# Reworked start-up: issue queue of the second pair of x tiles, position of the column-vector copy on VectorE, and TensorE's warm-up and waits before the first transposes

A Trainium2 kernel in raw Bass, reviewed for correctness before it was run.

## The reference

~~~python
import numpy as np
import jax
import jax.numpy as jnp
def _softmax(x, axis=-1):
    return jax.nn.softmax(x, axis=axis)
def _gelu(x):
    return jax.nn.gelu(x, approximate=True)
def _silu(x):
    return jax.nn.silu(x)
def _sigmoid(x):
    return jax.nn.sigmoid(x)
def _layernorm(x, axis=-1, eps=1e-05):
    m = jnp.mean(x, axis=axis, keepdims=True)
    v = jnp.var(x, axis=axis, keepdims=True)
    return (x - m) / jnp.sqrt(v + eps)
def _scatter_add(tgt, idx, src, axis=0):
    return tgt.at[idx].add(src)
def _segment_sum(src, seg, n):
    return jax.ops.segment_sum(src, seg, n)
kernel_name = 'mk_flamingo_gated_d1_seqx_r2_8cf811'
def setup_inputs(seed: int=0):
    np.random.seed(seed)
    _w = jnp.asarray
    def _rec_inputs():
        import jax
        import jax.numpy as jnp
        _rk = jax.random.key(seed)
        x = -0.0005207 + 1.001 * jax.random.normal(jax.random.fold_in(_rk, 1), (2, 2048, 512), jnp.float32)
        _lenS = 2048 - jax.random.randint(jax.random.fold_in(_rk, 7), (2,), 0, max(1, 2048 // 4) + 1, jnp.int32)
        _lenS2 = 77 - jax.random.randint(jax.random.fold_in(_rk, 8), (2,), 0, max(1, 77 // 4) + 1, jnp.int32)
        _ctx_1024P = jax.random.normal(jax.random.fold_in(_rk, 12), (2, 16, 512), jnp.float32)
        _ctx_1024c = jax.random.dirichlet(jax.random.fold_in(_rk, 512), 0.3 * jnp.ones((16,), jnp.float32), (2, 77))
        _ctx_1024t = jnp.einsum('bsk,bkd->bsd', _ctx_1024c, _ctx_1024P)
        _ctx_1024t = _ctx_1024t * jax.lax.rsqrt(jnp.mean(jnp.square(_ctx_1024t)) + 1e-12) * 0.953939
        ctx_1024 = 0.00191187 + 0.999416 * (_ctx_1024t + 0.3 * jax.random.normal(jax.random.fold_in(_rk, 612), (2, 77, 512), jnp.float32))
        _validS = jnp.arange(2048)[None, :] < _lenS[:, None]
        _validS2 = jnp.arange(77)[None, :] < _lenS2[:, None]
        _causal = jnp.tril(jnp.ones((2048, 2048), dtype=bool))
        mask_BxS_ff1 = jnp.where(jnp.ones((2, 2048), dtype=bool), 1.0, 0.0).astype(jnp.float32)
        mask_BxS2_ik0 = jnp.where(jnp.broadcast_to(_validS2[:, :], (2, 77)), 0, 1).astype(jnp.int32)
        _g = jax.random.normal(jax.random.fold_in(_rk, 9001), (2, 1), jnp.float32)
        _g = jnp.sign(_g) * jnp.maximum(jnp.abs(_g), 1.0) + (_g == 0) * 1.0
        g_xattn = _g[0]
        g_ffn = _g[1]
        return (x, ctx_1024, mask_BxS_ff1, mask_BxS2_ik0, g_xattn, g_ffn)
    x, ctx_1024, mask_BxS_ff1, mask_BxS2_ik0, g_xattn, g_ffn = _rec_inputs()
    def _L0_xattn_setup():
        import jax, jax.numpy as jnp
        import numpy as np
        B, F, T, D = (8, 128, 32, 512)
        NEG = -1e+30
        key = jax.random.key(seed)
        ks = jax.random.split(key, 10)
        s = 1.0 / np.sqrt(D)
        return {'features': jax.random.normal(ks[0], (B, F, D), jnp.float32), 'masks': jnp.ones((B, F), jnp.float32), 'textual_features': jax.random.normal(ks[1], (B, T, D), jnp.float32), 'q_masks': jax.random.randint(ks[2], (B, T), 0, 2, jnp.int32), 'Ws': jax.random.normal(ks[3], (D, D), jnp.float32) * s, 'W': jax.random.normal(ks[4], (D, D), jnp.float32) * s, 'w': jax.random.normal(ks[5], (D, 1), jnp.float32) * s, 'b': jax.random.normal(ks[6], (1, D), jnp.float32) * s, 'Wcw': jax.random.normal(ks[7], (1, D), jnp.float32) * s, 'bcw': jnp.zeros((1,), jnp.float32), 'Wcb': jax.random.normal(ks[8], (1, D), jnp.float32) * s, 'bcb': jnp.zeros((1,), jnp.float32)}
    _L0_xattn_all = _L0_xattn_setup()
    _L0_xattn_in = {k: v for k, v in _L0_xattn_all.items() if k in ('Ws', 'W', 'w', 'b', 'Wcw', 'bcw', 'Wcb', 'bcb')}
    del _L0_xattn_all
    def _L0_ffn_setup():
        import jax, jax.numpy as jnp
        import numpy as np
        QMAX = 127.0
        def _ste_round(v):
            return v + jax.lax.stop_gradient(jnp.round(v) - v)
        def _act_fake_quant(x, clip_factor):
            scale = jax.nn.sigmoid(clip_factor) * jnp.max(jnp.abs(x)) / QMAX
            return jnp.clip(_ste_round(x / scale), -QMAX - 1.0, QMAX) * scale
        def _weight_fake_quant(w):
            scale = jnp.max(jnp.abs(w), axis=1, keepdims=True) / QMAX
            return jnp.clip(_ste_round(w / scale), -QMAX - 1.0, QMAX) * scale
        key = jax.random.key(seed)
        k1, k2, k3, k4 = jax.random.split(key, 4)
        B, S, H, I = (8, 4096, 512, 1408)
        return {'x': jax.random.normal(k1, (B, S, H), dtype=jnp.float32), 'clip_x': jnp.full((1,), 4.0, dtype=jnp.float32), 'clip_down': jnp.full((1,), 4.0, dtype=jnp.float32), 'w_gate': jax.random.normal(k2, (I, H), dtype=jnp.float32) * 0.02, 'w_up': jax.random.normal(k3, (I, H), dtype=jnp.float32) * 0.02, 'w_down': jax.random.normal(k4, (H, I), dtype=jnp.float32) * 0.02}
    _L0_ffn_all = _L0_ffn_setup()
    _L0_ffn_in = {k: v for k, v in _L0_ffn_all.items() if k in ('clip_x', 'clip_down', 'w_gate', 'w_up', 'w_down')}
    del _L0_ffn_all
    return {'x': x, 'ctx_1024': ctx_1024, 'mask_BxS_ff1': mask_BxS_ff1, 'mask_BxS2_ik0': mask_BxS2_ik0, 'g_xattn': g_xattn, 'g_ffn': g_ffn, 'L0_xattn_Ws': _L0_xattn_in['Ws'], 'L0_xattn_W': _L0_xattn_in['W'], 'L0_xattn_w': _L0_xattn_in['w'], 'L0_xattn_b': _L0_xattn_in['b'], 'L0_xattn_Wcw': _L0_xattn_in['Wcw'], 'L0_xattn_bcw': _L0_xattn_in['bcw'], 'L0_xattn_Wcb': _L0_xattn_in['Wcb'], 'L0_xattn_bcb': _L0_xattn_in['bcb'], 'L0_ffn_clip_x': _L0_ffn_in['clip_x'], 'L0_ffn_clip_down': _L0_ffn_in['clip_down'], 'L0_ffn_w_gate': _L0_ffn_in['w_gate'], 'L0_ffn_w_up': _L0_ffn_in['w_up'], 'L0_ffn_w_down': _L0_ffn_in['w_down']}
def reference(x, ctx_1024, mask_BxS_ff1, mask_BxS2_ik0, g_xattn, g_ffn, L0_xattn_Ws, L0_xattn_W, L0_xattn_w, L0_xattn_b, L0_xattn_Wcw, L0_xattn_bcw, L0_xattn_Wcb, L0_xattn_bcb, L0_ffn_clip_x, L0_ffn_clip_down, L0_ffn_w_gate, L0_ffn_w_up, L0_ffn_w_down):
    import jax
    import jax.numpy as jnp
    def _L0_xattn_ref(features, masks, textual_features, q_masks, Ws, W, w, b, Wcw, bcw, Wcb, bcb):
        import jax, jax.numpy as jnp
        import numpy as np
        B, F, T, D = (8, 128, 32, 512)
        NEG = -1e+30
        txt_proj = jnp.einsum('btd,de->bte', textual_features, Ws)
        feat_proj = jnp.einsum('bfd,de->bfe', features, W)
        h = jnp.tanh(txt_proj[:, None, :, :] + feat_proj[:, :, None, :] + b[None, None, :, :][..., 0, :])
        rho = jnp.einsum('bftd,d->bft', h, w[:, 0])
        qm = q_masks.astype(jnp.float32)
        rho = rho + (1.0 - qm)[:, None, :] * NEG
        att = jax.nn.softmax(rho, axis=-1)
        txt_h = jnp.einsum('bft,btd->bfd', att, textual_features)
        w_s = jnp.tanh(jnp.einsum('bfd,od->bfo', txt_h, Wcw) + bcw)
        b_s = jnp.tanh(jnp.einsum('bfd,od->bfo', txt_h, Wcb) + bcb)
        return w_s * features + b_s
    def _L0_ffn_ref(x, clip_x, clip_down, w_gate, w_up, w_down):
        import jax, jax.numpy as jnp
        import numpy as np
        QMAX = 127.0
        def _ste_round(v):
            return v + jax.lax.stop_gradient(jnp.round(v) - v)
        def _act_fake_quant(x, clip_factor):
            scale = jax.nn.sigmoid(clip_factor) * jnp.max(jnp.abs(x)) / QMAX
            return jnp.clip(_ste_round(x / scale), -QMAX - 1.0, QMAX) * scale
        def _weight_fake_quant(w):
            scale = jnp.max(jnp.abs(w), axis=1, keepdims=True) / QMAX
            return jnp.clip(_ste_round(w / scale), -QMAX - 1.0, QMAX) * scale
        xq = _act_fake_quant(x, clip_x[0])
        gate = jnp.einsum('bsh,ih->bsi', xq, _weight_fake_quant(w_gate))
        up = jnp.einsum('bsh,ih->bsi', xq, _weight_fake_quant(w_up))
        h = _act_fake_quant(jax.nn.silu(gate) * up, clip_down[0])
        return jnp.einsum('bsi,hi->bsh', h, _weight_fake_quant(w_down))
    x = x + jnp.tanh(g_xattn[0]) * _L0_xattn_ref(_layernorm(x, axis=-1), mask_BxS_ff1, ctx_1024, mask_BxS2_ik0, L0_xattn_Ws, L0_xattn_W, L0_xattn_w, L0_xattn_b, L0_xattn_Wcw, L0_xattn_bcw, L0_xattn_Wcb, L0_xattn_bcb)
    x = x + jnp.tanh(g_ffn[0]) * _L0_ffn_ref(_layernorm(x, axis=-1), L0_ffn_clip_x, L0_ffn_clip_down, L0_ffn_w_gate, L0_ffn_w_up, L0_ffn_w_down)
    return x
_drawn_inputs = setup_inputs
def setup_inputs(seed=0):
    import zlib
    import numpy as np
    out = dict(_drawn_inputs(seed))
    spreads = {}
    factors = {'L0_xattn_b': 8.0}
    for name, (base, spread) in spreads.items():
        noise = np.random.default_rng([zlib.crc32(name.encode()), seed]).standard_normal(out[name].shape)
        drawn = base * np.exp(spread * noise) if base else spread * noise
        out[name] = jnp.asarray(drawn.astype(out[name].dtype))
    for name, factor in factors.items():
        out[name] = (out[name] * factor).astype(out[name].dtype)
    return out
~~~

## The kernel before

This version passed the check below.

Parts that the change does not touch are left out, as marked.

~~~python
import concourse.bass as bass
from concourse import mybir
from contextlib import ExitStack
def flamingo_gated_block(nc, x, ctx_in, q_mask, g_xattn, g_ffn, Ws, W, w, b, Wcw, bcw, Wcb, bcb,
                         clip_x, clip_down, w_gate, w_up, w_down, out, h_spill):
    f32 = mybir.dt.float32
    bf16 = mybir.dt.bfloat16
    i32 = mybir.dt.int32
    i16 = mybir.dt.int16
    ALU = mybir.AluOpType
    ACT = mybir.ActivationFunctionType
    AX = mybir.AxisListType.X
    B, S, D = x.shape
    T = ctx_in.shape[1]
    I = w_gate.shape[0]
    P = 128
    TILES = B * S // P
    BT = S // P
    EC = D // P
    IC = I // P
    RB = B * S // 512
    BTL = 4
    SLOTS = 6
    SPILLED = RB - SLOTS
    NEG = -1e30
    PAD = -3e38
    EPS = 1e-5
    QMAX = 127.0
    MAGIC = 12582912.0
    XSLOT = 7
    HALVES = (slice(0, 256), slice(256, 512))
    FEW = 5
    STAGE = EC * T
    PIECES = 3 * STAGE
    PER_B, LAST = STAGE, 2 * STAGE
    WIDTH = (S, S - 512, 512)
    SLOT, NSLOT = 3 * S, 3
    UNITS = []
# ... lines 39 to 42 left out
    UNIT_OF = [u for u, (_, n, _) in enumerate(UNITS) for _ in range(n)]
    EARLY, FIRST = 9, 6
    KG = -(-T // 32)
    Q4 = 4
    JT = 4
    GB = -(-T // JT)
    assert S == Q4 * 512 and B == 2 and D == Q4 * P and T <= 32 * KG
    x_rows = x.rearrange("b s d -> (b s) d")
    out_rows = out.rearrange("b s d -> (b s) d")
    x_tiles = x_rows.rearrange("(t p) d -> p t d", p=P)
    stack = ExitStack()
    with stack:
        def sb(name, shape, dt=f32):
            return stack.enter_context(nc.sbuf_tensor(name, shape, dt))
        def sem(name):
            return stack.enter_context(nc.semaphore(name))
# ... lines 59 to 78 left out
        FIT = EC * I // D
        def x_first(i):
            return early[:, i * D:(i + 1) * D] if i < FIT else late[:, (i - FIT) * D:(i - FIT + 1) * D]
        aux = sb("aux", [P, 7680])
# ... lines 83 to 109 left out
        rows16 = sb("rows16", [4 * EC, P])
        cols16 = sb("cols16", [P, 4, EC])
        wcol, bcol, cwcol = cols16[:, 0, :], cols16[:, 1, :], cols16[:, 2:4, :]
        scal = sb("scal", [P, 6])
        tg = sb("tg", [P, 2])
# ... lines 115 to 142 left out
        ps = stack.enter_context(nc.psum_tensor("ps", [P, 8 * 512], f32))
# ... lines 144 to 147 left out
        LB = 7
        TB, FB, WB, AB, SOFTB = (3, 4), (5, 6), (7, 4), (2, 7, 7, 7), (3, 4, 3, 4)
        y_ready = sem("y_ready")
        out_stored = [sem(f"out_stored{k}") for k in range(3)]
        x_in = [sem(f"x_in{k}") for k in range(BT // 2)]
        xs_in = [sem(f"xs_in{k}") for k in range(4)]
        w_in = [sem(f"w_in{k}") for k in range(2)]
# ... lines 155 to 171 left out
        cols_in = sem("cols_in")
        cols_transposed = sem("cols_transposed")
        cols_ready = sem("cols_ready")
        pool_step = sem("pool_step")
        consts_ready = sem("consts_ready")
# ... lines 177 to 231 left out
        NC = len(cuts)
# ... lines 233 to 245 left out
        MAX0_AT = {12 + 4 * i: i for i in range(BT)}
        TEXT_AT = {8 + 8 * (e - 1): e for e in range(1, EC)}
        BIAS_AT = {later(at): e for at, e in TEXT_AT.items()}
        SPREAD_AT, CROW_AT, MASK_AT = 15, 27, 80
        STATS_AT = {84 + 4 * i: i for i in range(BT)}
        CHAIN_AT = {148 + 2 * k: k for k in range(2)}
        NORM_AT = {172 + 6 * i: i for i in range(BT)}
        MAX1_AT = {at + 2: i for at, i in NORM_AT.items()}
        COPY_AT = {later(at): i for at, i in NORM_AT.items()}
        FEATS, FEAT_AT = [], {}
        for ph in range(B * EC):
            turns = {3: (-17, -9, 2, 10), 5: (20, 30, 40, 50)}.get(ph, (10, 20, 30, 40))
            for part in range(Q4 if ph < EC + 2 else Q4 - 1):
                if ph:
                    for k in range(EC):
                        FEAT_AT[(ph - 1) * T + turns[part] + 2 * k] = len(FEATS), k
                FEATS.append((ph // EC, ph % EC, part, ph % 2, part * 512))
        for k in range(2):
            for i in range(EC):
                FEAT_AT[(B * EC - 1) * T + 10 + 12 * k + 2 * i] = len(FEATS), i
            FEATS.append((1, 2 + k, Q4 - 1, 0, k * 512))
        LAST_FEAT = ((0, 3 * 512), (1, 3 * 512), (0, 0), (0, 512))
        FEAT_COPY_AT = {max(later(at), T * (FEATS[f][1] - 1)): f
                        for at, (f, k) in FEAT_AT.items() if k == EC - 1}
        def feats_before(p):
            if p >= LAST:
                return len(FEATS)
            return sum(bt * EC + e < p // T + 1 for bt, e, part, _, _ in FEATS[:-2])
        JOBS = [("gu", i) for i in range(IC)] + [("d", i) for i in range(EC)]
        NJOB = len(JOBS)
        JOB_AT = (59, 75, 91, 107, 123, 179, 204, 229, 262, 276, 290, 400, 430, 460, 490)
        QUANT_AT = {at + k: (job, k) for job, at in enumerate(JOB_AT) for k in range(4)}
        WT_AT = {at + 4 + h: (job, h) for job, at in enumerate(JOB_AT) for h in range(2)}
        WCOPY_AT = {later(at + 5): job for job, at in enumerate(JOB_AT)}
        WT_BYTES = [16 if kind == "d" else 32 for kind, _ in JOBS]
        RHO_AT = {PER_B + 9 + 6 * k: (0, k) for k in range(KG)}
        RHO_AT.update({LAST + 30 + 4 * k: (1, k) for k in range(KG)})
        TSCORE_AT = {PER_B + at: (0, c) for c, at in enumerate((18, 22, 40, 46))}
        TSCORE_AT.update({LAST + at: (1, c) for c, at in enumerate((46, 52, 100, 112))})
        SHIFT_AT = {PER_B + at: (0, c) for c, at in enumerate((32, 37, 54, 60))}
        SHIFT_AT.update({LAST + at: (1, c) for c, at in enumerate((84, 96, 140, 152))})
        EXP_AFTER = {UNIT_OF[at] + 1: bt for at, (bt, c) in SHIFT_AT.items() if c == Q4 - 1}
        SUMS_AT = {PER_B + at: (0, c) for c, at in enumerate((80, 88, 96, 104))}
        SUMS_AT.update({LAST + at: (1, c) for c, at in enumerate((180, 204, 228, 252))})
        ROWQ = (Q4, Q4 - 1)
        MSTD_AT, SD_AT = 520, 530
        def store_out(sp, n):
            rb, j = order2[n // 4], n % 4
            sp.wait_ge(y_ready, n + 1)
            sp.dma_start(out_rows[(4 * rb + j) * P:(4 * rb + j + 1) * P, :], y[:, n % 3, :])\
              .then_inc(out_stored[n % 3], 16)
        @block.sync
        def _(sp):
            def x_pair(g):
                for i in (2 * g, 2 * g + 1):
                    sp.dma_start(x_first(i), x_rows[i * P:(i + 1) * P, :]).then_inc(x_in[g], 16)
            x_pair(0)
            x_pair(1)
            sp.dma_start(w_sb[:, :, 0:P], W.rearrange("(k p) e -> p k e", p=P)[:, :, 0:P]).then_inc(w_in[0], 16)
            sp.dma_start(ws_sb[:, :, 0:P], Ws.rearrange("(k p) e -> p k e", p=P)[:, :, 0:P]).then_inc(ws_in[0], 16)
            for g in range(2, BT // 2):
                x_pair(g)
            sp.dma_start(ws_sb[:, :, P:D], Ws.rearrange("(k p) e -> p k e", p=P)[:, :, P:D]).then_inc(ws_in[1], 16)
            sp.dma_start(w_sb[:, :, P:D], W.rearrange("(k p) e -> p k e", p=P)[:, :, P:D]).then_inc(w_in[1], 16)
            def x_again(n):
                i = n % BT
                sp.dma_start(xs[:, i % 4, :], x_rows[(BT + i) * P:(BT + i + 1) * P, :]).then_inc(xs_in[i % 4], 16)
            def weight_in(job):
                kind, row = JOBS[job]
                if kind == "d":
                    sp.dma_start(wstage[:, :], w_down[row * P:(row + 1) * P, :]).then_inc(wt_in, 16)
                else:
                    sp.dma_start(wstage[:, 0:D], w_gate[row * P:(row + 1) * P, :]).then_inc(wt_in, 16)
                    sp.dma_start(wstage[:, D:2 * D], w_up[row * P:(row + 1) * P, :]).then_inc(wt_in, 16)
            for n in range(4):
                x_again(n)
            sp.wait_ge(crow_projected, 1)
            sp.wait_ge(txt_projected, EC)
            weight_in(0)
            for p in range(PIECES):
                if p in STATS_AT:
                    i = STATS_AT[p]
                    sp.wait_ge(stats_ready, BT + i + 1)
                    x_again(i + 4)
                if p in MAX1_AT and MAX1_AT[p] + 4 < BT:
                    i = MAX1_AT[p]
                    sp.wait_ge(max_ready, i + 1)
                    sp.wait_ge(xn_transposed, BT + i + 1)
                    x_again(i + 4)
                if p in QUANT_AT and QUANT_AT[p][1] == 3 and QUANT_AT[p][0] + 1 < NJOB:
                    sp.wait_ge(wq_ready, QUANT_AT[p][0] + 1)
                    weight_in(QUANT_AT[p][0] + 1)
            sp.wait_ge(max_ready, BT)
            sp.wait_ge(xn_transposed, TILES)
            def transpose_in(n):
                rb, j = n // 4, n % 4
                sp.wait_ge(xq_ready, n + 1)
                if n > 4:
                    sp.wait_ge(xqT_in, 16 * (n - 4))
                if rb >= 2 and j == 0:
                    sp.wait_ge(up_done, IC * (rb - 1))
                sp.dma_start_transpose(xqT[:, rb % 2, :, j * P:(j + 1) * P], xq[:, n % 2, :]).then_inc(xqT_in, 16)
            for n in range(TILES):
                if n >= 3:
                    sp.wait_ge(xu_ready, n - 2)
                sp.dma_start(xt[:, n % 3, :], x_rows[n * P:(n + 1) * P, :]).then_inc(xt_in[n % 3], 16)
                if n - 3 >= 4:
                    transpose_in(n - 3)
                r, c = n // 4 - 3, n % 4
                if 0 <= r < SPILLED:
                    sp.wait_ge(h_ready, IC * (r + 1))
                    cut = slice(*cuts[c])
                    sp.dma_start(h_spill[r][:, cut, :], h_slots[:, r, cut, :]).then_inc(h_stored[r], 16)
            for n in range(TILES - 3, TILES):
                transpose_in(n)
            def residual_in(n):
                rb, j = order2[n // 4], n % 4
                if n < 3:
                    sp.wait_ge(xu_ready, TILES - 2 + n)
                elif n < XSLOT:
                    sp.wait_ge(up_done, IC * (RB - 1) if n < 5 else IC * RB + 1)
                else:
                    sp.wait_ge(x1_ready, n - XSLOT + 1)
                sp.dma_start(xres[n % XSLOT], x_rows[(4 * rb + j) * P:(4 * rb + j + 1) * P, :])\
                  .then_inc(xr_in[n % XSLOT], 16)
            AHEAD = 4
            for n in range(AHEAD):
                residual_in(n)
            for n in range(TILES):
                q, j = n // 4, n % 4
                rb = order2[q]
                if n + AHEAD < TILES:
                    residual_in(n + AHEAD)
                if n >= 2:
                    store_out(sp, n - 2)
                k, c = (q - 1) // 2, 2 * ((q - 1) % 2) + j // 2
                if q >= 1 and k < SPILLED and j % 2 == 0:
                    if c == 0:
                        sp.wait_ge(h_stored[k], 16 * NC)
                    sp.wait_ge(hq_ready, 4 * (k + 1) + 1)
                    cut = slice(*cuts[c])
                    sp.dma_start(h_slots[:, slot2[k], cut, :], h_spill[k][:, cut, :]).then_inc(h_loaded[k], 16)
            store_out(sp, TILES - 2)
            for h, cols in enumerate(HALVES):
                rb, n = order2[RB - 1], TILES - 1
                sp.wait_ge(y_ready, n + 1 + h)
                sp.dma_start(out_rows[(4 * rb + 3) * P:(4 * rb + 4) * P, cols], y[:, n % 3, cols])\
                  .then_inc(out_stored[n % 3], 16)
            for s in range(3):
                sp.wait_ge(out_stored[s], 16 * (len(range(s, TILES, 3)) + (s == (TILES - 1) % 3)))
        @block.gpsimd
        def _(pool):
            nc.gpsimd.memset(ident[:, :], 0.0).then_inc(pool_step, 1)
            nc.gpsimd.memset(wslide[:, :, :], 0.0).then_inc(pool_step, 1)
            pool.wait_ge(pool_step, 2)
            nc.gpsimd.affine_select(out=ident[:, :], in_=ident[:, :], compare_op=ALU.not_equal, fill=1.0,
                                    base=0, pattern=[[-1, P]], channel_multiplier=1).then_inc(pool_step, 1)
            pool.wait_ge(pool_step, 3)
            nc.gpsimd.tensor_copy(identb[:, :], ident[:, :]).then_inc(consts_ready, 1)
            nc.gpsimd.memset(crow[:, :, :, :], 0.0).then_inc(consts_ready, 1)
            pool.wait_ge(cols_ready, 1)
            nc.gpsimd.tensor_copy(wslide[:, :, 31:32], wcol.unsqueeze(2)).then_inc(wslide_ready, 1)
            for c, src in enumerate((g_xattn, g_ffn, clip_x, clip_down, bcw, bcb)):
                pool.dma_start(scal[:, c:c + 1], src.partition_broadcast(P)).then_inc(scal_in, 16)
            for part in range(Q4):
                for k in range(KG):
                    n = min(32, T - 32 * k)
                    pool.dma_start(maski[32 * part:32 * part + n, k, :], q_mask[:, 32 * k:32 * k + n].rearrange("b g -> g b"),
                                   allow_slow_non_contiguous=True).then_inc(mask_in, 16)
            for j in range(JT):
                n = len(range(j, T, JT))
                pool.dma_start(mask_last[32 * j:32 * j + n, :], q_mask[1:2, j::JT].rearrange("b g -> g b"),
                               allow_slow_non_contiguous=True).then_inc(mask_in, 16)
        @block.scalar
        def _(act):
            act.dma_start(rows16[0:EC, :], w.rearrange("(k p) o -> k (p o)", p=P)).then_inc(cols_in, 16)
            for c, src in enumerate((b, Wcw, Wcb)):
                act.dma_start(rows16[EC * (c + 1):EC * (c + 2), :], src.rearrange("o (k p) -> (o k) p", p=P))\
                   .then_inc(cols_in, 16)
            act.wait_ge(x_in[0], 32)
            act.dma_start(txt, ctx_in.rearrange("b t d -> t b d")).then_inc(text_in, 16)
            def copy_first(i):
                act.wait_ge(xn_transposed, i + 1)
                nc.scalar.activation(xnT[:, :, i * P:(i + 1) * P], bank(TB[i % 2]).rearrange("p (k c) -> p k c", k=EC),
                                     ACT.Identity).then_inc(xnT_ready, 1)
            def copy_feat_first(part):
                act.wait_ge(projected, part + 1)
                nc.scalar.activation(feat[:, 0, part * 512:(part + 1) * 512], bank(FB[part % 2]), ACT.Identity)\
                  .then_inc(feat_ready, 1)
            def early_tanh(part, t0, t1):
                act.wait_ge(feat_ready, part + 1)
                act.wait_ge(atxt_ready, 1)
                cols = slice(part * 512, (part + 1) * 512)
                for t in range(t0, t1):
                    last = nc.scalar.activation(ring[:, t * S + part * 512:t * S + part * 512 + 512], feat[:, 0, cols], ACT.Tanh, bias=atxt[:, 0, t:t + 1])
                    if part == Q4 - 1:
                        last.then_inc(early_done, 1)
            for i in range(4):
                copy_first(i)
            act.wait_ge(txt_transposed, 1)
            for h in range(2):
                last = nc.scalar.activation(txtT[:, 2 * h:2 * h + 2, :],
                                            bank(h)[:, 0:2 * B * T].rearrange("p (k n) -> p k n", k=2), ACT.Identity)
            last.then_inc(txt_copied, 1)
            copy_feat_first(0)
            act.wait_ge(txt_projected, 1)
            nc.scalar.activation(atxt[:, 0, :], bank(AB[0])[:, 0:B * T], ACT.Identity, bias=bcol[:, 0:1])\
              .then_inc(atxt_ready, 1)
            for i in range(4, 8):
                copy_first(i)
            early_tanh(0, 0, FIRST)
            copy_feat_first(1)
            for i in range(8, 12):
                copy_first(i)
            early_tanh(1, 0, FIRST)
            copy_feat_first(2)
            early_tanh(2, 0, FIRST)
            held = ring[:, FIRST * S:EARLY * S].rearrange("p (t r) -> p t r", t=EARLY - FIRST)
            act.wait_ge(half_sums, EARLY - FIRST)
            nc.scalar.activation(held[:, :, 0:S // 2], held[:, :, 0:S // 2], ACT.Tanh)
            early_tanh(Q4 - 1, 0, FIRST)
            act.wait_ge(half_sums, 2 * (EARLY - FIRST))
            nc.scalar.activation(held[:, :, S // 2:S], held[:, :, S // 2:S], ACT.Tanh).then_inc(early_done, EARLY - FIRST)
            act.wait_ge(scal_in, 96)
            nc.scalar.activation(tg[:, :], scal[:, 0:2], ACT.Tanh)
            nc.scalar.activation(sig[:, :], scal[:, 2:4], ACT.Exp, scale=-1.0).then_inc(gates_ready, 1)
            def exp_scores(bt):
                act.wait_ge(shifted, Q4 * (bt + 1))
                es = e_sb[:, :, 0:ROWQ[bt] * KG * 32]
                nc.scalar.activation(es, es, ACT.Exp).then_inc(exp_done, 1)
            for u in range(UNIT_OF[EARLY], len(UNITS)):
                first, n, width = UNITS[u]
                at = u % NSLOT * SLOT
# ... lines 479 to 544 left out
            for j in range(1, 4):
                scale_h(0, j)
            for q in range(RB):
                for j in range(4):
                    if q + 1 < RB:
                        scale_h(q + 1, j)
                    residual(4 * q + j)
        @block.vector
        def _(dve):
            steps = [0]
            def link(ins):
                steps[0] += 1
                ins.then_inc(dve_step, 1)
                dve.wait_ge(dve_step, steps[0])
            v = nc.vector
            def move(dst, src):
                return v.tensor_scalar(dst, src, 1.0, None, ALU.mult)
            def chained(lead, ops):
                for k, op in enumerate(ops):
                    if lead + k:
                        dve.wait_ge(dve_chain, lead + k)
                    ins = op()
                    ins.then_inc(dve_chain, 1)
            def rsqrt_ops(o, a, t, q):
                return [lambda: v.tensor_scalar(o.bitcast(i32), a.bitcast(i32), -0.5, float(0x5f3759df),
                                                ALU.mult, ALU.add),
                        lambda: v.tensor_tensor(t, o, o, ALU.mult),
                        lambda: v.tensor_tensor(t, t, a, ALU.mult),
                        lambda: v.scalar_tensor_tensor(q, t, -10.0 / 3.0, t, ALU.add, ALU.mult),
                        lambda: v.scalar_tensor_tensor(o, q, 5.0, o, ALU.add, ALU.mult),
                        lambda: v.tensor_tensor(t, o, o, ALU.mult),
                        lambda: v.scalar_tensor_tensor(t, t, -0.5 * 0.375 ** 3, a, ALU.mult, ALU.mult),
                        lambda: v.scalar_tensor_tensor(o, t, 1.5 * 0.375, o, ALU.add, ALU.mult)]
            def mean_rstd_ops(s):
                st, mn, rs = bn[:, s, :], mean[:, s], rstd[:, s]
                a, c, q = ta[:, s], tb[:, s], var[:, s]
                return [lambda: v.tensor_tensor(mn, st[:, :, 1], st[:, :, 4], ALU.add),
                        lambda: v.tensor_scalar(mn, mn, 0.5, None, ALU.mult),
                        lambda: v.tensor_tensor(a, st[:, :, 1], st[:, :, 4], ALU.subtract),
                        lambda: v.scalar_tensor_tensor(a, a, 0.25, a, ALU.mult, ALU.mult),
                        lambda: v.scalar_tensor_tensor(c, st[:, :, 2], D * EPS, st[:, :, 5], ALU.add, ALU.add),
                        lambda: v.scalar_tensor_tensor(c, c, 1.0 / D, a, ALU.mult, ALU.add)] + rsqrt_ops(rs, c, a, q)
            STAT = 6 + 8
            def stats_of(src, i):
                v.bn_stats(bn[:, i, :], src).then_inc(stats_ready, 1)
            def block_stats(first, n, turn):
                dve.wait_ge(stats_ready, first + n)
                chained(STAT * turn, mean_rstd_ops(slice(first, first + n)))
            def normalise(buf, i, turn):
                dve.wait_ge(dve_chain, STAT * (turn + 1))
                v.tensor_scalar(buf, buf, mean[:, i:i + 1], rstd[:, i:i + 1], ALU.subtract, ALU.mult)\
                 .then_inc(xn_ready, 1)
            def row_max(buf, i):
                dve.wait_ge(xn_ready, i + 1)
                return v.tensor_reduce(mxn[:, i:i + 1], buf, AX, ALU.max, apply_absolute_value=True)
            v.memset(negm[:, :, :], PAD)
            v.memset(neg_last[:, :], PAD)
            dve.wait_ge(cols_transposed, 1)
            v.tensor_copy(cols16[:, :, :], bank(7)[:, 0:4 * EC].rearrange("p (c k) -> p c k", c=4))\
             .then_inc(cols_ready, 1)
            def first_stats(g0, g1, turn):
                for g in range(g0, g1):
                    dve.wait_ge(x_in[g], 32)
                    for i in (2 * g, 2 * g + 1):
                        stats_of(x_first(i), i)
                block_stats(2 * g0, 2 * (g1 - g0), turn)
                for i in range(2 * g0, 2 * g1):
                    normalise(x_first(i), i, turn)
            def text_bias(e):
                dve.wait_ge(txt_projected, e + 1)
                v.tensor_scalar(atxt[:, e, :], bank(AB[e])[:, 0:B * T],
                                bcol[:, e:e + 1], None, ALU.add).then_inc(atxt_ready, 1)
            first_stats(0, 2, 0)
            first_stats(2, 4, 1)
            first_stats(4, 6, 2)
            first_stats(6, BT // 2, 3)
            for i in range(12, BT):
                dve.wait_ge(xnT_ready, i)
                dve.wait_ge(xn_transposed, i + 1)
                v.tensor_copy(xnT[:, :, i * P:(i + 1) * P], bank(TB[i % 2]).rearrange("p (k c) -> p k c", k=EC))\
                 .then_inc(xnT_ready, 1)
            def half_sum(half):
                rows = slice(half * S // 2, (half + 1) * S // 2)
                for t in range(FIRST, EARLY):
                    v.tensor_scalar(ring[:, t * S:(t + 1) * S][:, rows], feat[:, 0, rows], atxt[:, 0, t:t + 1], None,
                                    ALU.add).then_inc(half_sums, 1)
            dve.wait_ge(atxt_ready, 1)
            dve.wait_ge(feat_ready, 2)
            half_sum(0)
            dve.wait_ge(feat_ready, 3)
            dve.wait_ge(projected, 4)
            move(feat[:, 0, 3 * 512:S], bank(FB[1])).then_inc(feat_ready, 1)
            dve.wait_ge(feat_ready, 4)
            half_sum(1)
            def masks():
                dve.wait_ge(mask_in, 16 * (Q4 * KG + JT))
                full = T // 32
                v.tensor_scalar(negm[:, 0:full, :], maski[:, 0:full, :], -NEG, NEG, ALU.mult, ALU.add)
                for part in range(Q4):
                    rows = slice(32 * part, 32 * part + T - 32 * full)
                    v.tensor_scalar(negm[rows, full:KG, :], maski[rows, full:KG, :], -NEG, NEG, ALU.mult, ALU.add)
                for j in range(JT):
                    rows = slice(32 * j, 32 * j + len(range(j, T, JT)))
                    v.tensor_scalar(neg_last[rows, :], mask_last[rows, :], -NEG, NEG, ALU.mult, ALU.add)
            dve.wait_ge(consts_ready, 2)
            def add_text(p):
                e, t = p // T % EC, p % T
                if p < PER_B:
                    src, bt = feat[:, e % 2, :], 0
                elif p < LAST:
                    src, bt = feat[:, e % 2, 0:S - 512], 1
                else:
                    home, col = LAST_FEAT[e]
                    src, bt = feat[:, home, col:col + 512], 1
                if free_at(p):
                    dve.wait_ge(scored, free_at(p))
                v.tensor_scalar(ring[:, place(p)], src, atxt[:, e, bt * T + t:bt * T + t + 1], None,
                                ALU.add).then_inc(sums_ready, 1)
            def copy_xnT(i):
                dve.wait_ge(xn_transposed, BT + i + 1)
                dve.wait_ge(projected, Q4 * EC)
                v.tensor_copy(xnT[:, :, i * P:(i + 1) * P], bank(TB[i % 2]).rearrange("p (k c) -> p k c", k=EC))\
                 .then_inc(xnT_ready, 1)
            def copy_feat(n):
                _, _, _, home, col = FEATS[n]
                dve.wait_ge(projected, n + 1)
                move(feat[:, home, col:col + 512], bank(FB[n % 2])).then_inc(feat_ready, 1)
            def soft_rho(bt, k):
                dve.wait_ge(scored, PER_B * (bt + 1))
                v.tensor_scalar(rho_sb[:, k, :], bank(k), negm[:, k, bt:bt + 1], None, ALU.add).then_inc(rho_copied, 1)
            def by_tile(t):
# ... lines 676 to 759 left out
            for p in range(EARLY, PIECES):
                if p == SPREAD_AT:
                    dve.wait_ge(cols_ready, 1)
                    v.tensor_copy(wcb_bc, cwcol.unsqueeze(3).to_broadcast([P, 2, EC, P])).then_inc(wc_spread, 1)
                if p == MASK_AT:
# ... lines 765 to 774 left out
                if p in MAX0_AT:
                    i = MAX0_AT[p]
                    row_max(x_first(i), i)
                if p in STATS_AT:
                    i = STATS_AT[p]
# ... lines 780 to 927 left out
                v.tensor_scalar(hq[:, 0, chunks, 0:P], h_int[:, slot2[0], chunks, 0, 0:P], -QMAX - 1.0, QMAX,
                                ALU.max, ALU.min).then_inc(hq_ready, 1)
            for j in range(1, 4):
                clip_h(0, j)
            dve.wait_ge(scol_scaled, 1)
            for q in range(RB):
                for j in range(4):
                    n = 4 * q + j
                    if q + 1 < RB:
                        clip_h(q + 1, j)
                    dve.wait_ge(down_done, n + 1)
                    if n >= 3:
                        dve.wait_ge(out_stored[n % 3], 16 * (n // 3))
                    if n == TILES - 1:
                        dve.wait_ge(x1_ready, n + 1)
                        for h, cols in enumerate(HALVES):
                            dve.wait_ge(down_done, n + 1 + h)
                            v.tensor_tensor(y[:, n % 3, cols], bank((n + h) % 6)[:, cols], scol[:, cols], ALU.mult)\
                             .then_inc(y_scaled, 1)
                            dve.wait_ge(y_scaled, n + 1 + h)
                            v.tensor_tensor(y[:, n % 3, cols], y[:, n % 3, cols], x1[:, n % 4, cols], ALU.add)\
                             .then_inc(y_ready, 1)
                        break
                    v.tensor_tensor(y[:, n % 3, :], bank(n % 6), scol, ALU.mult).then_inc(y_scaled, 1)
                    dve.wait_ge(y_scaled, n + 1)
                    dve.wait_ge(x1_ready, n + 1)
                    v.tensor_tensor(y[:, n % 3, :], y[:, n % 3, :], x1[:, n % 4, :], ALU.add).then_inc(y_ready, 1)
        @block.tensor
        def _(pe):
            mm = nc.tensor.matmul
            def transpose_rows(buf, i):
                pe.wait_ge(xn_ready, i + 1)
                if i >= 2:
                    pe.wait_ge(xnT_ready, i - 1)
                for k in range(EC):
                    last = nc.tensor.transpose(bank(TB[i % 2])[:, k * P:(k + 1) * P], buf[:, k * P:(k + 1) * P], ident[:, :])
                last.then_inc(xn_transposed, 1)
            def project(n, steps=range(EC)):
                bt, e, part, _, _ = FEATS[n]
                if 0 in steps:
                    pe.wait_ge(xnT_ready, BT * bt + 4 * (part + 1))
                    if n >= 2:
                        pe.wait_ge(feat_ready, n - 1)
                for k in steps:
                    last = mm(bank(FB[n % 2]), w_sb[:, k, e * P:(e + 1) * P], xnT[:, k, part * 512:(part + 1) * 512],
                              start=(k == 0), stop=(k == EC - 1), skip_group_check=True)
                if EC - 1 in steps:
                    last.then_inc(projected, 1)
            def project_text(e):
                for k in range(EC):
                    last = mm(bank(AB[e])[:, 0:B * T], ws_sb[:, k, e * P:(e + 1) * P],
                              txtT[:, k, :], start=(k == 0), stop=(k == EC - 1))
                last.then_inc(txt_projected, 1)
            def keep_warm(n, to=WB[0]):
                for _ in range(n):
                    mm(bank(to)[:, 0:P], identb[:, :], identb[:, :], start=True, stop=True)
            pe.wait_ge(consts_ready, 1)
            pe.wait_ge(cols_in, 64)
            nc.tensor.transpose(bank(7)[:, 0:4 * EC], rows16[:, :], ident[0:4 * EC, 0:4 * EC])\
              .then_inc(cols_transposed, 1)
            pe.wait_ge(cols_ready, 1)
            keep_warm(60)
            for i in range(4):
                transpose_rows(x_first(i), i)
            pe.wait_ge(text_in, 16)
            for k in range(EC):
                for bt in range(B):
                    col = (k % 2) * B * T + bt * T
                    last = nc.tensor.transpose(bank(k // 2)[:, col:col + T], txt[:, bt, k * P:(k + 1) * P],
                                               ident[0:T, 0:T])
            last.then_inc(txt_transposed, 1)
            pe.wait_ge(w_in[0], 16)
            project(0)
            pe.wait_ge(txt_copied, 1)
            pe.wait_ge(ws_in[0], 16)
            project_text(0)
            for i in range(4, 8):
                transpose_rows(x_first(i), i)
            project(1)
            keep_warm(6)
            for i in range(8, 12):
                transpose_rows(x_first(i), i)
            keep_warm(8)
            project(2)
            for i in range(12, BT):
                transpose_rows(x_first(i), i)
            keep_warm(10)
            project(3)
            keep_warm(12)
            pe.wait_ge(wslide_ready, 1)
            pe.wait_ge(atxt_ready, 1)
            def score(p):
                e, t = p // T % EC, p % T
                unit = ring[:, place(p)]
                if p < EARLY:
                    pe.wait_ge(early_done, p + 1)
                elif p == UNITS[UNIT_OF[p]][0]:
                    pe.wait_ge(tanh_done, UNIT_OF[p] + 1 - UNIT_OF[EARLY])
                if p < LAST:
                    k, g = t // 32, t % 32
                    for part in range(Q4 if p < PER_B else Q4 - 1):
                        last = mm(bank(k)[32 * part:32 * part + 32, :], wslide[:, e, 31 - g:63 - g],
                                  unit[:, part * 512:(part + 1) * 512], start=(e == 0 and g == 0), stop=True,
                                  skip_group_check=True)
                else:
                    j, g = t % JT, t // JT
                    last = mm(bank(LB)[32 * j:32 * j + 32, :], wslide[:, e, 31 - g:63 - g], unit,
                              start=(e == 0 and g == 0), stop=True, skip_group_check=True)
                last.then_inc(scored, 1)
            def transpose_last():
                pe.wait_ge(rho_copied, 2 * KG + 1)
                for c in range(Q4):
                    last = nc.tensor.transpose(bank(SOFTB[0])[:, c * P:(c + 1) * P], rho_sb[:, 0, c * P:(c + 1) * P],
                                               ident[:, :])
                last.then_inc(rho_transposed, 1)
            def transpose_scores(bt, c):
                if c >= 2:
                    pe.wait_ge(shifted, Q4 * bt + c - 1)
                for k in range(KG):
# ... lines 1047 to 1065 left out
            for p in range(PIECES):
# ... lines 1067 to 1106 left out
                if p in (UNITS[-5][0], UNITS[-4][0], UNITS[-3][0]):
                    keep_warm(16, 0)
                score(p)
            pe.wait_ge(shifted, Q4 * B)
            transpose_last()
            keep_warm(140)
            pe.wait_ge(max_spread, 1)
            nc.tensor.transpose(bank(6)[:, 0:P], bcast[:, :], ident[:, :]).then_inc(max_transposed, 1)
            keep_warm(34)
            FIRST_STEPS = 3
            def transpose_xq(n):
# ... lines 1118 to 1160 left out
            for n, rows in enumerate(HALVES):
                for g in range(2):
# ... lines 1163 to 1166 left out
                    last.then_inc(up_done if g else gate_done, 1)
            keep_warm(12)
            pe.wait_ge(max_spread, 2)
            nc.tensor.transpose(bank(6)[:, 0:P], bcast[:, :], ident[:, :]).then_inc(max_transposed, 1)
            keep_warm(42)
            pe.wait_ge(hscale_ready, 1)
            for q in range(RB):
# ... lines 1174 to 1192 left out
_INS = ['x', 'ctx_1024', 'mask_BxS2_ik0', 'g_xattn', 'g_ffn', 'L0_xattn_Ws', 'L0_xattn_W', 'L0_xattn_w',
        'L0_xattn_b', 'L0_xattn_Wcw', 'L0_xattn_bcw', 'L0_xattn_Wcb', 'L0_xattn_bcb', 'L0_ffn_clip_x',
        'L0_ffn_clip_down', 'L0_ffn_w_gate', 'L0_ffn_w_up', 'L0_ffn_w_down']
def kernel(**inputs):
# ... lines 1197 to 1202 left out
    for name in _INS:
        a = _np.ascontiguousarray(inputs[name])
        arrays[f"in_{name}_dram"] = a
        args.append(nc.dram_tensor(f"in_{name}_dram", a.shape, _mybir.dt.from_np(a.dtype), kind="ExternalInput").ap())
    shape = arrays["in_x_dram"].shape
    out = nc.dram_tensor("out_0_dram", shape, _mybir.dt.float32, kind="ExternalOutput").ap()
    ffn = arrays["in_L0_ffn_w_gate_dram"].shape[0]
    spill = nc.dram_tensor("hidden_spill", (2, 128, ffn // 128, 512), _mybir.dt.float32, kind="Internal").ap()
# ... lines 1211 to 1214 left out
~~~

## The change

The change shortens the kernel's opening. The second pair of x tiles is issued from ScalarE's DMA queue, so that SyncE reaches the first weight slices sooner. VectorE starts the layer-norm statistics of the first four tiles at once and copies the transposed column vectors into `cols16` afterwards. TensorE warms its clock with `keep_warm(72)` while the column DMAs are in flight, then goes from the column transpose straight to the row transposes without a round trip through VectorE.

~~~diff
--- before.py
+++ after.py
@@ -299,9 +299,8 @@
             def x_pair(g):
                 for i in (2 * g, 2 * g + 1):
                     sp.dma_start(x_first(i), x_rows[i * P:(i + 1) * P, :]).then_inc(x_in[g], 16)
             x_pair(0)
-            x_pair(1)
             sp.dma_start(w_sb[:, :, 0:P], W.rearrange("(k p) e -> p k e", p=P)[:, :, 0:P]).then_inc(w_in[0], 16)
             sp.dma_start(ws_sb[:, :, 0:P], Ws.rearrange("(k p) e -> p k e", p=P)[:, :, 0:P]).then_inc(ws_in[0], 16)
             for g in range(2, BT // 2):
                 x_pair(g)
@@ -417,8 +416,10 @@
                 pool.dma_start(mask_last[32 * j:32 * j + n, :], q_mask[1:2, j::JT].rearrange("b g -> g b"),
                                allow_slow_non_contiguous=True).then_inc(mask_in, 16)
         @block.scalar
         def _(act):
+            for i in (2, 3):
+                act.dma_start(x_first(i), x_rows[i * P:(i + 1) * P, :]).then_inc(x_in[1], 16)
             act.dma_start(rows16[0:EC, :], w.rearrange("(k p) o -> k (p o)", p=P)).then_inc(cols_in, 16)
             for c, src in enumerate((b, Wcw, Wcb)):
                 act.dma_start(rows16[EC * (c + 1):EC * (c + 2), :], src.rearrange("o (k p) -> (o k) p", p=P))\
                    .then_inc(cols_in, 16)
@@ -598,11 +599,8 @@
                 dve.wait_ge(xn_ready, i + 1)
                 return v.tensor_reduce(mxn[:, i:i + 1], buf, AX, ALU.max, apply_absolute_value=True)
             v.memset(negm[:, :, :], PAD)
             v.memset(neg_last[:, :], PAD)
-            dve.wait_ge(cols_transposed, 1)
-            v.tensor_copy(cols16[:, :, :], bank(7)[:, 0:4 * EC].rearrange("p (c k) -> p c k", c=4))\
-             .then_inc(cols_ready, 1)
             def first_stats(g0, g1, turn):
                 for g in range(g0, g1):
                     dve.wait_ge(x_in[g], 32)
                     for i in (2 * g, 2 * g + 1):
@@ -614,8 +612,11 @@
                 dve.wait_ge(txt_projected, e + 1)
                 v.tensor_scalar(atxt[:, e, :], bank(AB[e])[:, 0:B * T],
                                 bcol[:, e:e + 1], None, ALU.add).then_inc(atxt_ready, 1)
             first_stats(0, 2, 0)
+            dve.wait_ge(cols_transposed, 1)
+            v.tensor_copy(cols16[:, :, :], bank(7)[:, 0:4 * EC].rearrange("p (c k) -> p c k", c=4))\
+             .then_inc(cols_ready, 1)
             first_stats(2, 4, 1)
             first_stats(4, 6, 2)
             first_stats(6, BT // 2, 3)
             for i in range(12, BT):
@@ -981,13 +982,12 @@
             def keep_warm(n, to=WB[0]):
                 for _ in range(n):
                     mm(bank(to)[:, 0:P], identb[:, :], identb[:, :], start=True, stop=True)
             pe.wait_ge(consts_ready, 1)
+            keep_warm(72)
             pe.wait_ge(cols_in, 64)
             nc.tensor.transpose(bank(7)[:, 0:4 * EC], rows16[:, :], ident[0:4 * EC, 0:4 * EC])\
               .then_inc(cols_transposed, 1)
-            pe.wait_ge(cols_ready, 1)
-            keep_warm(60)
             for i in range(4):
                 transpose_rows(x_first(i), i)
             pe.wait_ge(text_in, 16)
             for k in range(EC):
~~~

## The check

The check is the build for the chip, then a run in the instruction-level simulator with its race detector on. The run must end, and the outputs must be finite and agree with the reference within bounds. The ways it can end:

A. it passes
B. a data race: two accesses to the same memory (SBUF, PSUM or DRAM) that nothing orders, a PSUM bank conflict among them
C. a semaphore race: a wait that different increments can meet, or an increment or clear that is not ordered with a wait and can change what the wait sees
D. deadlock or hang: instructions wait on each other for ever, whether the build finds the cycle, the simulator stops, or the run times out
E. NaN or inf turns up in an output or on the way
F. wrong values: finite, but they differ from the reference by more than the check allows
G. a read of memory that was never written or still holds another tile's data, or an access out of bounds
H. the build refuses the kernel: no space, an operand or instruction that the hardware rules do not allow, or a check of the builder such as low-precision accumulation
I. the chip stops the program with an error

## The review, before the run

**x tiles 2 and 3.** The ACT loop issues the two DMAs that `x_pair(1)` issued, to the same `x_first(2)` and `x_first(3)`. Each adds 16 to `x_in[1]`, and `first_stats` waits for 32, the full total. SyncE's later loop starts at `g = 2`, so nothing is loaded twice. These are the first writes of those bytes. Safe.

**Deadlock.** VectorE now needs `x_in[0]`, `x_in[1]` and its own chain before it waits for `cols_transposed`. TensorE reaches the column transpose after `consts_ready` and `cols_in` only, neither of which depends on VectorE. TensorE's row transposes 0 to 3 need `xn_ready` 1 to 4, which VectorE raises before it waits for `cols_transposed`. There is no cycle. The `dve_chain` counts (14 per turn) are unchanged, because the moved copy increments only `cols_ready`.

**PSUM bank 7.** `keep_warm` defaults to `WB[0]`, which is bank 7. The 72 warm-up matmuls and the column transpose are on the same engine in program order, and the transpose comes last. VectorE then reads 16 columns of bank 7.
- TensorE's next work uses banks 3 and 4 (`TB`), 0 and 1 (text), 5 (`FB[0]`), 2 (`AB[0]`) and 6 (`FB[1]`).
- It returns to bank 7 at `keep_warm(6)`, after rows 4 to 7, which wait for `xn_ready` 5 to 8.
- Those increments come from `first_stats(2, 4, 1)`, behind the copy in VectorE's in-order stream. The kernel already relies on such in-order completion in `early_tanh`, where only the last part signals.
- So the removed wait is covered for bank 7. `identb` is covered by `consts_ready`.

**`cols16`.** The removed `pe.wait_ge(cols_ready, 1)` also ordered this buffer. VectorE writes it in `v.tensor_copy(cols16[:, :, :], ...)`. Its readers are:
- GpSimd's `wslide` copy, behind `pool.wait_ge(cols_ready, 1)`. Safe.
- VectorE at `SPREAD_AT`, behind `dve.wait_ge(cols_ready, 1)`. Safe.
- VectorE's `text_bias(e)` for e ≥ 1. Its `txt_projected` count comes from the main score loop, after `pe.wait_ge(wslide_ready, 1)`, which follows `cols_ready` through GpSimd. Safe.
- ScalarE's `nc.scalar.activation(atxt[:, 0, :], bank(AB[0])[:, 0:B * T], ACT.Identity, bias=bcol[:, 0:1])`. `bcol` is `cols16[:, 1, :]`. The only wait directly before it is `act.wait_ge(txt_projected, 1)`.

The last reader deserves the least trust. In the old version TensorE waited for `cols_ready` before any row transpose, so `txt_projected` ≥ 1 implied that the copy was done. In the new version the path back from `txt_projected` = 1 runs as follows:
- `project_text(0)` waits for `txt_copied` (ScalarE) and `ws_in[0]` (a DMA).
- `project(0)` before it waits for `xnT_ready` ≥ 4 (ScalarE's `copy_first(0..3)`) and `w_in[0]`.
- The text transposes wait for `text_in`.
- Row transposes 0 to 3 wait for `xn_ready` ≥ 4.

The newest VectorE instruction on that path is `normalise` of tile 3, the last of `first_stats(0, 2, 0)`. The `cols16` copy now stands just after it in VectorE's stream. ScalarE's earlier waits (`xn_transposed`, `txt_transposed`, `projected`) lead back to the same place. `copy_first(4)`, which would need tile 4 and so the copy, comes after the `atxt` activation. ScalarE never waits for `cols_ready`.

So VectorE's write of `cols16` and ScalarE's read of `bcol` are unordered. The Trainium skill's architecture overview says engines run in parallel and synchronise only through semaphores. In time the copy should land several microseconds before the read, since four PSUM copies, the text transposes and two projections lie between. The values would then probably be right, and stale or unwritten bytes are unlikely. An ordering-based race detector should still report the pair.

**Numerics, shapes, dtypes.** No arithmetic, shape or dtype changes, and no new operand form that the build could refuse.

Chances: A 9%, B 84%, C 2%, D 1%, E 1%, F 1%, G 1%, H 0.5%, I 0.5%.
Forecast: B.

## The result

The version failed with a data race.

~~~text
RaceCondition: Single-core race (core 0)
READ(cols16) without proper synchronization with prior op WRITE(cols16) which is DVE instruction #25, but this READ is only synchronized with DVE instructions through #24.
Prior Instruction I-1585 : DVE TensorCopy wait:S[cols_transposed]>=1 out=[dt.float32@cols16_set:[[16, 128], [1, 16]]] in=[dt.float32@ps_set+3584:[[4096, 128], [1, 16]]]  update:S[cols_ready]++1
Current Instruction I-562 : ACT Activation wait:S[txt_projected]>=1 out=[dt.float32@atxt_set:[[616, 128], [1, 154]]] in=[dt.float32@ps_set+1024:[[4096, 128], [1, 154]], dt.float32@cols16_set+4:[[16, 128], [1, 1]], 1, 0] func=ActivationFunctionType.Identity  update:S[atxt_ready]++1
~~~

## The repair

A later version passed the same check. Against the failing version:

~~~diff
--- before.py
+++ after.py
@@ -443,18 +443,19 @@
                         last.then_inc(early_done, 1)
             for i in range(4):
                 copy_first(i)
             act.wait_ge(txt_transposed, 1)
             for h in range(2):
                 last = nc.scalar.activation(txtT[:, 2 * h:2 * h + 2, :],
                                             bank(h)[:, 0:2 * B * T].rearrange("p (k n) -> p k n", k=2), ACT.Identity)
             last.then_inc(txt_copied, 1)
             copy_feat_first(0)
+            act.wait_ge(cols_ready, 1)
             act.wait_ge(txt_projected, 1)
             nc.scalar.activation(atxt[:, 0, :], bank(AB[0])[:, 0:B * T], ACT.Identity, bias=bcol[:, 0:1])\
               .then_inc(atxt_ready, 1)
             for i in range(4, 8):
                 copy_first(i)
             early_tanh(0, 0, FIRST)
             copy_feat_first(1)
             for i in range(8, 12):
                 copy_first(i)
~~~

## Why

**The pair.** The tool names a write and a read of `cols16`. The write is VectorE's `v.tensor_copy(cols16[:, :, :], bank(7)[:, 0:4 * EC]...)`. The read is ScalarE's `nc.scalar.activation(atxt[:, 0, :], bank(AB[0])[:, 0:B * T], ACT.Identity, bias=bcol[:, 0:1])`.

The operands match the code. `ps_set+3584` is bank 7, and `ps_set+1024` is bank 2, which is `AB[0]`. `cols16_set+4` is `cols16[:, 1, 0]`, the first column of `bcol`, since EC = 4.

**Why it was ordered before.** ScalarE never waited for `cols_ready` before this read. The order came indirectly, through TensorE. TensorE ran `pe.wait_ge(cols_ready, 1)` before any row transpose and raised `txt_projected` much later. ScalarE's `act.wait_ge(txt_projected, 1)` therefore implied that the copy was done.

**What the change did.** Two edits act together.
- The TensorE wait was deleted, so `txt_projected` no longer carries `cols_ready`.
- The copy was moved behind `first_stats(0, 2, 0)`, so it became later than everything on VectorE that the path still implies.

**The arithmetic of the message.** VectorE's instructions before the moved copy are:
- 2 memsets, `negm` and `neg_last`;
- 4 `bn_stats`;
- 14 chained operations (6 in `mean_rstd_ops` plus 8 in `rsqrt_ops`);
- 4 normalisations.

That makes 24, and the copy is the 25th. The row transposes of tiles 0 to 3 wait for `xn_ready` up to 4, and the fourth increment belongs to instruction 24. The later steps (`xnT_ready`, `projected`, `txt_copied`, `txt_projected`) add nothing newer from VectorE. This is the message's "only synchronized with DVE instructions through #24" against "DVE instruction #25".

By the same reckoning each edit alone would have kept this pair ordered. With the copy in its old place it would be the third instruction, covered by 25. With the TensorE wait kept, `cols_ready` would still travel to `txt_projected`. Neither variant was run.

**The repair.** It adds one line, `act.wait_ge(cols_ready, 1)`, just before `act.wait_ge(txt_projected, 1)`. `cols_ready` is incremented once, by the copy itself, so reaching 1 means that the copy has completed. The reader now waits for the writer directly. This cures the fault: it adds the missing edge and does not merely silence the check.

It adds no cycle. The copy waits for `cols_transposed`, which needs `consts_ready` and `cols_in`, and it follows `first_stats(0, 2, 0)`, which needs x tiles 0 to 3. None of these waits for this activation. The version passed.

**What the repair keeps.** The repair leaves the whole change in place: the x tiles issued from ScalarE's queue, `keep_warm(72)` ahead of the column transpose, the moved copy and the deleted TensorE wait. The first two have no part in the fault. Since that version passed, none of these needed a further repair for this check.

**Not settled.** The message does not show whether any value came out wrong. The time the change gains, and what the added wait costs, are not shown.

## On a chip

The missing order is real on a chip: the Trainium skill's overview says engines run in parallel and synchronise only through semaphores, so ScalarE could read `bcol` before the copy and put a wrong bias into `atxt` for the first feature chunk. By the code this looks unlikely in practice, because the copy comes straight after the normalisation of tile 3 while the read waits for row transposes, ScalarE copies, text transposes and projections. No chip run is shown.

## The review in hindsight

The review was right, and it named the same pair that the tool reported. The deciding step was to list every reader of `cols16` after the deletion of `pe.wait_ge(cols_ready, 1)`, instead of judging that wait by bank 7 alone, which the review had found covered.

It then walked back from `txt_projected` = 1 and found that "The newest VectorE instruction on that path is `normalise` of tile 3", with the copy just after it. That is the tool's #24 against #25.

One estimate has no support in what is printed: that the copy should land "several microseconds before the read". The direction follows from the code, but the figure was not derived. The forecast does not depend on it. The review could also have said that the deletion and the move were needed together.

## What to carry to other kernels

When a wait is removed, list every buffer that its semaphore's producer, an earlier instruction on the same engine, or work that this engine had waited for by then (on other engines, DMAs included) writes or reads, and every engine that reads or overwrites that buffer, including engines that inherited the order through a third engine. Then find the newest producer instruction that each such engine's remaining waits imply, and check that the producer's access is not after it. This walk by program order suits an in-order engine such as VectorE; it does not carry over to DMAs, which can complete out of issue order. Moving a producer later in its own stream needs the same walk, since waits on its neighbours may have covered it by program order alone. Where an inherited order is lost, a direct wait by the reader on the writer's own semaphore, at a count that is reached only once that write has completed, as in the repair, restores the order of that pair.
